# A change to a kernel

A Trainium2 kernel in raw Bass. Each change is traced through the code before it is run; then its result is given, and at the end why.

## The inputs

The reference program's inputs, by name, type and shape:

~~~text
x: float32 [8, 1024, 128]
adj: int32 [8, 1024, 1024]
L0_gnn_W: float32 [256, 128]
L0_gnn_b: float32 [128]
L1_gnn_Wqkv: float32 [384, 128]
L1_gnn_bqkv: float32 [384]
L1_gnn_Wo: float32 [128, 128]
L1_gnn_bo: float32 [128]
L1_gnn_ln1_g: float32 [128]
L1_gnn_ln1_b: float32 [128]
L1_gnn_W1: float32 [512, 128]
L1_gnn_b1: float32 [512]
L1_gnn_W2: float32 [128, 512]
L1_gnn_b2: float32 [128]
L1_gnn_ln2_g: float32 [128]
L1_gnn_ln2_b: float32 [128]
~~~

## The kernel

This version passes the check below. Parts that the changes do not touch are left out, as marked.

~~~python
import concourse.bass as bass
from concourse import mybir
from contextlib import ExitStack
fp32 = mybir.dt.float32
bf16 = mybir.dt.bfloat16
fp16 = mybir.dt.float16
i32 = mybir.dt.int32
ALU = mybir.AluOpType
ACT = mybir.ActivationFunctionType
AX = mybir.AxisListType
B, N, C = 8, 1024, 128
P = 128
T = N // P
HALF = N // 2
TH = T // 2
S = 25
LW = 32
DEST, COUNT = 25, 26
# ... lines 19 to 23 left out
MASKED = -float(2 ** 100)
# ... lines 25 to 31 left out
CW = N // CHUNKS
MAGIC = float(0x5F3759DF)
# ... lines 34 to 39 stand in the diff
FAR_AT = {0: [(0, 0), (1, 1)], 1: [(2, 0)], 2: [(3, 1), (4, 0)], 4: [(5, 1)], 5: [(6, 2)], 6: [(7, 2)]}
NEAR_AT = {17: [(0, 2), (1, 0)], 20: [(2, 2)], 21: [(3, 2)], 23: [(4, 2)], 24: [(5, 2), (6, 0)], 25: [(7, 2)]}
# ... lines 42 to 50 left out
MASK_AT = {7: 0, 9: 1, 11: 2, 13: 3, 15: 4, 17: 5, 19: 6, 21: 7}
AGGS = 4
# ... lines 53 to 59 stand in the diff
    def step(self, ins):
# ... lines 61 to 67 left out
def program(nc, x, adj, L0_W, L0_b, Wqkv, bqkv, Wo, bo, ln1_g, ln1_b, W1, b1, W2, b2, ln2_g, ln2_b, out):
    h_rows = nc.dram_tensor("h_rows", [B * (N + 1), C], fp32).ap()
    lists = [nc.dram_tensor("neighbour_lists%d" % k, [N, LW], i32).ap() for k in range(2)]
    pooled = [nc.dram_tensor("pooled_rows%d" % k, [N, C], fp32).ap() for k in range(2)]
    ctx = ExitStack()
    with ctx:
        def sb(name, shape, dt=fp32):
            return ctx.enter_context(nc.sbuf_tensor(name, shape, dt))
        def sem(name):
            return ctx.enter_context(nc.semaphore(name))
        identf = sb("identf", [P, P])
        identb = sb("identb", [P, P], bf16)
        negident = sb("negident", [P, P], bf16)
        before = sb("before", [P, P], bf16)
# ... lines 82 to 87 left out
        level = sb("level", [P, COUNT])
# ... lines 89 to 91 left out
        woT = sb("woT", [P, C])
# ... lines 93 to 95 left out
        bias_t = sb("bias_tiles", [P, 3, C], bf16)
# ... lines 97 to 99 left out
        bvc = sb("bvc", [P, 1])
        b1c = sb("b1c", [P, FC])
        g1c = sb("g1c", [P, 2])
        xh = sb("xh", [P, T, C])
        adj_t = sb("adj_t", [P, 2, N], i32)
        adj_m = sb("adj_m", [P, N], i32)
        keys = sb("keys", [P, T, N], fp16)
        vals = sb("vals", [P, T, LW], fp16)
# ... lines 108 to 113 stand in the diff
        abovesum = sb("abovesum", [P, COUNT], bf16)
# ... lines 115 to 118 left out
        crowded_i = sb("crowded_i", [1, 1], i32)
        lsorted = sb("lsorted", [P, 2, T, LW], i32)
        nba = sb("nb_low", [P, 2, NA, C])
        nbb = sb("nb_high", [P, S - NA, C])
        agg = sb("agg", [P, AGGS, C])
# ... lines 124 to 131 left out
        ag = sb("ag", [P, T, C])
# ... lines 133 to 162 left out
        bv_wide = wstage[:, 2944:3072]
        stage_b2 = wstage[:, 3072:3200]
        zero_rows = wstage[0:B, 3712:3840]
# ... lines 166 to 169 left out
        s_setup = sem("setup")
        s_setup_dve = sem("setup_dve")
        s_w_in = sem("w_in")
        s_wT_ready = sem("wT_ready")
# ... lines 174 to 181 stand in the diff
        s_adj_in1 = sem("adj_in1")
# ... lines 183 to 185 left out
        s_x_in = sem("x_in")
        s_rstd1 = sem("rstd1")
        s_h_ready = sem("h_ready")
        s_h_rows_out = sem("h_rows_out")
# ... lines 190 to 197 left out
        s_pool = [sem("pool%d" % t) for t in range(T)]
        s_more = [[sem("more%d_%d" % (f, t)) for t in range(T)] for f in range(B)]
        s_pooled = sem("pooled")
        s_pooled_out = [sem("pooled_out%d" % k) for k in range(AGGS)]
        s_hl_in = sem("hl_in")
        s_ag_in = sem("ag_in")
# ... lines 204 to 219 left out
        s_largest = sem("largest")
# ... lines 221 to 256 left out
        def live(g):
            return 0 <= g < B
        def rows_of(t):
            return t.rearrange("(t p) c -> p t c", p=P)
        def graph(t, g):
            return rows_of(t[g, :, :])
# ... lines 263 to 269 left out
        def projected(a, g, h, f):
            if a == 0:
                return queries_of(g, f, h)
            cols = slice(h * HALF, (h + 1) * HALF)
# ... lines 274 to 276 left out
        def closing(s, n, late, early):
            pairs = []
            for h in range(2):
                if live(s - 1) and not (s == B and h == 0) and n in late[h]:
                    pairs.append((s - 1, h, late[h]))
# ... lines 282 to 287 stand in the diff
                spans.append(nba[:, i % 2, lo:min(hi, NA), :])
            if hi > NA:
                spans.append(nbb[:, max(lo, NA) - NA:hi - NA, :])
            return spans
        with nc.Block() as block:
            @block.sync
            def _(sp):
                def load_list_tile(l, t):
                    i = l * T + t
                    if i >= 2:
                        sp.wait_ge(s_adj_used, i - 1)
                    sp.dma_start(adj_t[:, t % 2, :], adj[l, t * P:(t + 1) * P, :]).then_inc(ADJ[t % 2], 16)
                def load_shift(g, qh):
                    sp.wait_ge(s_nflag, g + 1)
                    wide = sp.value_load(nflag_i[0:1, g % 2:g % 2 + 1], min_val=0, max_val=1)
                    with sp.If(wide > 0):
                        sp.wait_ge(s_gshift, 4 * g + 2 * qh + 2)
                        for h in range(HEADS):
                            q = queries_of(h // GROUP, g, qh)
                            at = h % GROUP * SPAN + (D - first_row(h) % SPAN)
                            sp.dma_start(q[at:at + 1, :], shf[h * TH:(h + 1) * TH, :]).then_inc(s_shift_in, 16)
                    with sp.Else():
                        sp.sem_inc(s_shift_in, 16 * HEADS)
                def turn_values(f, hg):
                    sp.wait_ge(s_v_sb, 2 * f + 2)
                    if f:
                        sp.wait_ge(s_pv, STEPS * f - (0 if hg else T))
                    for a in range(GROUP):
                        at = a * SPAN
                        h = hg * GROUP + a
                        sp.dma_start(va[0:P - at, hg, a, :, :], v_rows[at:P, h, :, :]).then_inc(VA[hg], 16)
                        if a:
                            sp.dma_start(va[P - at:P, hg, a, :, :], v_rows[0:at, h, :, :]).then_inc(VA[hg], 16)
                def sent(f):
                    for k in range(AGGS):
                        sp.wait_ge(s_pooled_out[k], 16 * T // AGGS * f)
                def store_half(p, h):
                    sp.wait_ge(s_out_ready, 2 * p + h + 1)
                    k = slice(h * TH, (h + 1) * TH)
                    sp.dma_start(graph(out, p)[:, k, :], y2[:, k, :]).then_inc(s_out_stored, 16)
                def store_h_rows(l):
                    sp.wait_ge(s_h_ready, T * (l + 1))
                    if l == 0:
                        sp.wait_ge(s_zero_out, 16)
                    sp.dma_start(rows_of(table(l)), xh[:, :, :]).then_inc(s_h_rows_out, 16)
                def load_x1_half(f, h):
                    k = slice(h * TH, (h + 1) * TH)
                    sp.dma_start(x1[:, f % 2, k, :], graph(x, f)[:, k, :]).then_inc(s_x1_in, 16)
                for s in range(-3, B + 1):
                    g, p, f, r, l = s, s - 1, s + 1, s + 2, s + 3
# ... lines 338 to 356 stand in the diff
                        sent(f + 1)
                        if f:
                            sp.wait_ge(s_aT_ready, 2 * f)
# ... lines 360 to 384 stand in the diff
            @block.gpsimd
            def _(pool):
                pool.memset(identf[:, :], 0.0)
# ... lines 388 to 391 left out
                pool.memset(zero_rows, 0.0)
                pool.memset(head_sum[:, :, :], 1.0).then_inc(s_setup, 1)
                pool.wait_ge(s_setup, 1)
                for mat, v in ((identf, 1.0), (identb, 1.0), (negident, MASKED)):
# ... lines 396 to 403 left out
                pool.iota(level_i[:, :], pattern=[[1, COUNT]], base=0, channel_multiplier=0).then_inc(s_setup, 1)
                pool.wait_ge(s_setup, 2)
# ... lines 406 to 410 left out
                pool.memset(v_rows[:, :, :, :], 1.0).then_inc(s_setup, 1)
                def load_lists(r):
                    pool.wait_ge(s_lists_out, 16 * T * (r + 1))
                    k = r % 2
                    pool.dma_start(lsorted[:, k, :, :], rows_of(lists[k])).then_inc(s_lists_in, 16)
                def scatter_lists(r):
                    pool.wait_ge(s_ranks, 2 * (r + 1))
                    k = r % 2
                    for t in range(T):
                        pool.indirect_dma_start(out=lists[k][:, :], out_offset=bass.IndirectOffsetOnAxis(ap=rank_i[:, t:t + 1], axis=0),
                                                in_=lst[:, t, :], in_offset=None).then_inc(s_lists_out, 16)
                def send(f, t):
                    pool.wait_ge(s_pooled, f * T + t + 1)
                    k = f % 2
                    pool.indirect_dma_start(out=pooled[k][:, :], out_offset=bass.IndirectOffsetOnAxis(ap=lsorted[:, k, t, DEST:DEST + 1], axis=0),
                                            in_=agg[:, t % AGGS, :], in_offset=None).then_inc(s_pooled_out[t % AGGS], 16)
                def gather_tile(f, t):
# ... lines 428 to 433 stand in the diff
                            if k in (lo, NA) and k >= NA and i >= 1:
                                pool.wait_ge(s_pooled, i)
                            dst = nba[:, i % 2, k, :] if k < NA else nbb[:, k - NA, :]
                            pool.indirect_dma_start(out=dst, out_offset=None, in_=h_rows[0:(f + 1) * (N + 1), :],
                                                    in_offset=bass.IndirectOffsetOnAxis(ap=lsorted[:, f % 2, t, k:k + 1], axis=0)).then_inc(landed, 16)
                    def further(lo, cuts):
                        with pool.If(n > lo):
# ... lines 441 to 469 stand in the diff
                pool.wait_ge(s_h2_ready, 2 * B)
                nc.gpsimd.tensor_tensor(x1[:, (B - 1) % 2, :, :], x1[:, (B - 1) % 2, :, :], rows[:, B2R:B2R + 1, :].to_broadcast([P, T, C]), ALU.add).then_inc(s_x1b, 1)
                for k in range(AGGS):
                    pool.wait_ge(s_pooled_out[k], 16 * T // AGGS * B)
            @block.vector
            def _(dve):
# ... lines 476 to 483 left out
                def inverse_roots(mv, w, tiles=(0, T)):
# ... lines 485 to 493 left out
                    for _ in range(3):
                        ch.link(nc.vector.tensor_tensor(w[:, 3, :], w[:, 2, :], w[:, 2, :], ALU.mult))
                        ch.link(nc.vector.tensor_tensor(w[:, 3, :], w[:, 3, :], w[:, 1, :], ALU.mult))
                        ch.link(nc.vector.scalar_tensor_tensor(out=w[:, 2, :], in0=w[:, 3, :], scalar=1.5, in1=w[:, 2, :],
                                                               op0=ALU.subtract, op1=ALU.mult))
                    ch.step(nc.vector.tensor_scalar(w[:, 4, :], w[:, 2, :], -1.0, None, ALU.mult))
                    return nc.vector.tensor_tensor(w[:, 3, :], mv[:, :, 0], w[:, 2, :], ALU.mult)
                def setup():
                    nc.vector.memset(lst[:, :, :], 0)
                    nc.vector.memset(cb[:, :], 0.0).then_inc(s_setup_dve, 1)
                    dve.wait_ge(s_setup, 2)
                    nc.vector.tensor_copy(prio[:, :], adj_m[:, :])
                    nc.vector.tensor_copy(level[:, :], level_i[:, :]).then_inc(s_setup_dve, 1)
                    dve.wait_ge(s_setup_dve, 2)
# ... lines 508 to 521 stand in the diff
                    ch.link(nc.vector.tensor_tensor(stage_rows, stage_rows, stage_part[:, 0, :, :], ALU.subtract))
# ... lines 523 to 525 left out
                    ch.link(nc.vector.tensor_scalar(diag1[:, :], identf[:, :], g1c[:, 0:1], None, ALU.mult))
                    dve.wait_ge(s_b1_ready, 1)
                    nc.vector.tensor_tensor(b1c[:, :], b1c[:, :], m[:, 0, 0:FC], ALU.add).then_inc(s_bias_ready, 1)
                def list_tile(l, t):
                    dve.wait_ge(ADJ[t % 2], 16 * (TH * l + t // 2 + 1))
                    nc.vector.scalar_tensor_tensor(out=keys[:, t, :], in0=adj_t[:, t % 2, :], scalar=0.0, in1=prio[:, :],
                                                   op0=ALU.not_equal, op1=ALU.mult).then_inc(s_adj_used, 1)
                    dve.wait_ge(s_adj_used, l * T + t + 1)
                    for c in range(CHUNKS):
                        ch.step(nc.vector.max(cand[:, t, 8 * c:8 * c + 8], keys[:, t, c * CW:(c + 1) * CW]))
                def merge_pair(t0):
# ... lines 537 to 551 left out
                def find_crowded():
                    eighth = cand[:, :, :].rearrange("p t (c k) -> p t c k", k=8)[:, :, :, 7]
                    ch.link(nc.vector.tensor_reduce(full[:, 1:1 + T], eighth, AX.X, ALU.max))
                    nc.vector.tensor_reduce(full[:, 0:1], full[:, 1:1 + T], AX.X, ALU.max).then_inc(s_full_ready, 1)
                def crowded_tiles(r):
# ... lines 557 to 572 left out
                def make_lists(r):
                    ch.link(nc.vector.tensor_scalar(rprod[:, :, 0:S], vals[:, :, 0:S], 0.0, None, ALU.is_gt))
                    ch.link(nc.vector.tensor_reduce(cnt[:, :], rprod[:, :, 0:S], AX.X, ALU.add))
                    levels = level[:, :].rearrange("p (a v) -> p a v", a=1).to_broadcast([P, T, COUNT])
                    counts = cnt[:, :].rearrange("p (t a) -> p t a", a=1).to_broadcast([P, T, COUNT])
                    ch.step(nc.vector.tensor_tensor(above[:, :, :], counts, levels, ALU.is_gt))
                    ch.link(nc.vector.tensor_tensor(onehot[:, :, :], counts, levels, ALU.is_equal))
                    ch.link(nc.vector.tensor_reduce(rprod[:, 0, :], above[:, :, :].rearrange("p t v -> p v t"), AX.X, ALU.add))
                    nc.vector.tensor_copy(abovesum[:, :], rprod[:, 0, :]).then_inc(s_rank_in, 1)
                    if r:
                        dve.wait_ge(s_lists_out, 16 * T * r)
                    ch.step(nc.vector.tensor_scalar(lst[:, :, 0:S], vals[:, :, 0:S], -1.0, float(N + r * (N + 1)), ALU.mult, ALU.add))
                    ch.step(nc.vector.tensor_copy(lst[:, :, DEST:DEST + 1], node_i[:, :].rearrange("p (t a) -> p t a", a=1)))
                    nc.vector.tensor_copy(lst[:, :, COUNT:COUNT + 1], cnt[:, :].rearrange("p (t a) -> p t a", a=1)).then_inc(s_ranks, 1)
                def list_ranks(r):
                    dve.wait_ge(s_rank_counts, r + 1)
                    dve.wait_ge(s_ranks, 2 * r + 1)
                    ch.settle()
# ... lines 591 to 596 stand in the diff
                    if t == 0:
                        dve.wait_ge(s_lists_in, 16 * (f + 1))
# ... lines 599 to 612 stand in the diff
                            with dve.Else():
                                dve.wait_ge(s_more[f][t], 16 * (hi - lo))
                                for v in slots_of(t, i, lo, hi):
                                    fold(v)
                                if many > ch.n - at:
                                    dve.sem_inc(s_chain, many - (ch.n - at))
                            ch.n = at + many
                        else:
# ... lines 621 to 632 stand in the diff
                    ch.settle()
                    dve.sem_inc(s_pooled, 1)
                def context(g, u):
# ... lines 636 to 641 left out
                    nc.vector.tensor_tensor(o, c[:, :, :, 0:D], rd, ALU.mult).then_inc(s_ctxn, 1)
                def residual(p, halves):
                    for h in halves:
                        dve.wait_ge(s_proj_ready, 2 * p + h + 1)
                        k = slice(h * TH, (h + 1) * TH)
                        nc.vector.scalar_tensor_tensor(out=y[:, k, :], in0=h2[:, p % 2, k, :], scalar=0.0,
                                                       in1=m[:, h, :].rearrange("p (t c) -> p t c", t=TH), op0=ALU.max, op1=ALU.add).then_inc(s_y_ready, 1)
# ... lines 649 to 652 left out
                    for t in range(*tiles):
                        nc.vector.tensor_scalar(y[:, t, :], y[:, t, :], nw3[:, 4, t:t + 1], nw3[:, 3, t:t + 1], ALU.mult, ALU.add).then_inc(s_n_ready, 1)
                def finish(p, h):
# ... lines 656 to 662 left out
                    dve.wait_ge(s_qk_ready, 4 * min(p + 2, B))
                    if p:
                        dve.wait_ge(s_out_stored, 32 * p)
                    for t in range(*tiles):
                        nc.vector.tensor_scalar(y2[:, t, :], ffn(t), nw4[:, 4, t:t + 1], nw4[:, 3, t:t + 1], ALU.mult, ALU.add).then_inc(s_ffn_used, 1)
# ... lines 668 to 670 left out
                    nc.vector.tensor_tensor(y2[:, k, :], y2[:, k, :], x1[:, p % 2, k, :], ALU.add).then_inc(s_out_ready, 1)
                def first_norm(l):
                    dve.wait_ge(s_x_in, 16 * (l + 1))
                    moments(lambda t: xh[:, t, :], st1, mv1)
                    inverse_roots(mv1, nw1).then_inc(s_rstd1, 1)
                def linear(f):
                    dve.wait_ge(s_x1_in, 32 * (f + 1))
                    for h in range(2):
                        dve.wait_ge(s_lin_ready, 2 * f + h + 1)
                        v = x1[:, f % 2, h * TH:(h + 1) * TH, :]
                        nc.vector.scalar_tensor_tensor(out=v, in0=m[:, h, :].rearrange("p (t c) -> p t c", t=TH), scalar=0.0, in1=v,
                                                       op0=ALU.max, op1=ALU.add).then_inc(s_lin_used, 1)
# ... lines 683 to 689 left out
                def largest(f, j):
                    a, h = PROJECTIONS[j]
                    dve.wait_ge(s_qk_sb, 8 * f + 2 * j + 2)
                    nc.vector.tensor_reduce(amax[:, a, h:h + 1], m[:, PROJ_BANK[j], :], AX.X, ALU.max, apply_absolute_value=True).then_inc(s_largest, 1)
                def products(f):
                    dve.wait_ge(s_largest, 4 * f + 4)
                    ch.link(nc.vector.tensor_reduce(pmax[:, :], amax[:, :, :], AX.X, ALU.max))
                    ch.link(nc.vector.tensor_tensor(pmax[:, :], pmax[:, :], bqk_abs[:, :, 0], ALU.add))
                    nc.vector.tensor_tensor(prod[:, :], pmax[:, 0:1], pmax[:, 1:2], ALU.mult).then_inc(s_prod_ready, 1)
                def flag(f):
                    dve.wait_ge(s_flag_row, f + 1)
                    ch.link(nc.vector.tensor_reduce(nflag[0:1, :], m[0:1, 2, 0:HEADS], AX.X, ALU.max))
                    nc.vector.tensor_scalar(nflag_i[0:1, f % 2:f % 2 + 1], nflag[0:1, :], SAFE, None, ALU.is_gt).then_inc(s_nflag, 1)
                def wide_maxima(g, qh):
# ... lines 704 to 707 left out
                    with dve.If(wide > 0):
                        for i in range(count):
                            dve.wait_ge(s_gscores, at + i + 1)
                            nc.vector.tensor_reduce(shift[:, i:i + 1], sc[:, 2 * (i % 2):2 * (i % 2) + 2, :].rearrange("p a n -> p (a n)"),
                                                    AX.X, ALU.max).then_inc(s_gmax, 1)
                        dve.wait_ge(s_gmax, at + count)
                        nc.vector.tensor_scalar(shift[:, :], shift[:, :], -1.0, None, ALU.mult).then_inc(s_gshift, 1)
# ... lines 715 to 718 left out
                        dve.sem_inc(s_gshift, 2)
# ... lines 720 to 728 stand in the diff
                    if live(r):
                        find_crowded()
                        crowded_tiles(r)
                        make_lists(r)
                    if live(f):
                        pool_tile(f, 4)
                    if live(p):
                        residual(p, (1,) if s == B else (0, 1))
                    if live(f):
# ... lines 738 to 746 stand in the diff
                        pool_tile(f, 6)
# ... lines 748 to 759 stand in the diff
                    if live(f):
                        pool_tile(f, 7)
                    if live(p) and s < B:
# ... lines 763 to 769 left out
                    if s == B - 1:
# ... lines 771 to 789 stand in the diff
                    if live(g):
# ... lines 791 to 820 stand in the diff
            @block.scalar
            def _(act):
                def load_weights():
# ... lines 824 to 826 left out
                    act.dma_start(wstage[:, 3 * C:4 * C], Wo[:, :]).then_inc(s_w_in, 16)
# ... lines 828 to 833 stand in the diff
                        act.dma_start(stage_rows[:, j, :], v.rearrange("(a n) -> a n", a=1).to_broadcast([P, C])).then_inc(s_w_in, 16)
                    act.dma_start(stage_b2, b2.rearrange("(a n) -> a n", a=1).to_broadcast([P, C])).then_inc(s_w_in, 16)
                    act.wait_ge(s_setup, 3)
# ... lines 837 to 843 left out
                        act.dma_start(b1c[:, j:j + 1], b1[j * C:(j + 1) * C].rearrange("(p a) -> p a", a=1)).then_inc(s_w_in, 16)
# ... lines 845 to 851 stand in the diff
                        act.wait_ge(s_wT_ready, 1)
# ... lines 853 to 855 left out
                    nc.scalar.activation(woT[:, :], sc[:, 0, 3 * C:4 * C], ACT.Copy).then_inc(s_wT_sb, 1)
# ... lines 857 to 892 left out
                def first_norm(l, t):
                    if t == 0:
                        act.wait_ge(s_rstd1, l + 1)
                    nc.scalar.activation(xh[:, t, :], xh[:, t, :], ACT.Relu, bias=nw1[:, 3, t:t + 1], scale=nw1[:, 4, t:t + 1]).then_inc(s_h_ready, 1)
# ... lines 897 to 907 left out
                def value_rows(f, h):
# ... lines 909 to 911 left out
                        act.wait_ge(s_va_in1, VA_LOADS * f)
# ... lines 913 to 918 stand in the diff
                for s in range(-3, B + 1):
                    g, p, f, r, l = s, s - 1, s + 1, s + 2, s + 3
                    for n in range(STEPS):
# ... lines 922 to 934 left out
                        for e, h, at in closing(s, n, HID_AT, EARLY_HID_AT):
                            for k, bank in at[n]:
# ... lines 937 to 943 stand in the diff
                            if n in (18, 19):
# ... lines 945 to 960 left out
            def _(pe):
# ... lines 962 to 967 left out
                def transposes(bank, src, done):
                    refill(bank)
                    for t in range(TH):
                        last = nc.tensor.transpose(m[:, bank, t * C:(t + 1) * C], src[:, t, :], identf[:, :])
                    last.then_inc(done, 1)
                def setup():
                    pe.wait_ge(s_w_in, W_LOADS)
                    pe.wait_ge(s_setup, 3)
                    for g in range(3):
                        for j in range(4):
                            k = 4 * g + j
                            last = nc.tensor.transpose(sc[:, g, j * C:(j + 1) * C], wstage[:, k * C:(k + 1) * C], identf[:, :])
# ... lines 980 to 982 left out
                        last = nc.tensor.matmul(m[:, 0, c:c + 1], stage_w1[:, c * P:(c + 1) * P], g1c[:, 1:2], start=True, stop=True)
# ... lines 984 to 991 stand in the diff
                    refill(bank)
# ... lines 993 to 1027 left out
                def wide_pass(g, qh):
# ... lines 1029 to 1047 left out
                    nc.tensor.transpose(sc[0:count, 0, 0:P], shift[:, :], identf[:, :]).then_inc(s_gshift_row, 1)
# ... lines 1049 to 1073 left out
                def contexts(i):
# ... lines 1075 to 1077 left out
                    if i == 0:
                        pe.wait_ge(s_setup_dve, 1)
# ... lines 1080 to 1131 left out
                def linear(f, h):
                    refill(h)
                    bias_rows(h, L0B)
                    pe.wait_ge(s_hT_sb, 2 * f + h + 1)
                    pe.wait_ge(s_aT_sb, 2 * f + h + 1)
                    for t in range(TH):
                        cols = slice((h * TH + t) * P, (h * TH + t + 1) * P)
                        o = m[:, h, t * C:(t + 1) * C]
                        nc.tensor.matmul(o, hT[:, cols], w_l0[:, 0, :], start=False, stop=False)
                        last = nc.tensor.matmul(o, aT[:, cols], w_l0[:, 1, :], start=False, stop=(t == TH - 1))
                    last.then_inc(s_lin_ready, 1)
                    freed[h] = (s_lin_used, 2 * f + h + 1)
# ... lines 1144 to 1170 left out
                for s in range(-3, B + 1):
                    g, p, f, r, l = s, s - 1, s + 1, s + 2, s + 3
                    for n in range(STEPS):
# ... lines 1174 to 1203 left out
                        if live(r):
                            full_at, counts_at = rank_steps(r)
                            if n == full_at:
# ... lines 1207 to 1209 left out
                                nc.tensor.transpose(m[0:1, bank, 0:P], full[:, 0:1], identf[:, :]).then_inc(s_full_rows, 1)
# ... lines 1211 to 1213 left out
                        if live(f):
# ... lines 1215 to 1221 left out
                                freed[bank] = (s_near_ready, T * f + kt + 1)
# ... lines 1223 to 1228 stand in the diff
                                linear(f, n - 21)
# ... lines 1230 to 1262 left out
~~~

## The check

Each version is built for the chip and then run in the instruction-level simulator with its race detector on. The run must end, and the outputs must be finite and agree with the reference within bounds. A version can fail by a data race, a semaphore race, a deadlock, NaN or inf, wrong values, a read of memory that it has not written, or a refusal by the build. The simulator fills memory that was never written with NaN and refuses most reads of bytes that still belong to an earlier tile.

## Change 1, to the kernel above

~~~diff
--- before.py
+++ after.py
@@ -34,6 +34,7 @@
 NA = 13
 BASE = [16, 11, 10, 9, 8, 7, 6, 5]
 CUTS = [[18, 20, S], [12, S], [11, S], [10, S], [9, S], [8, S], [7, S], [6, S]]
+FIRST = 5
 L0B, BO, B12 = range(3)
 G2, B2R = range(2)
 PROJECTIONS = [(0, 0), (1, 0), (1, 1), (0, 1)]
@@ -53,7 +54,15 @@
 def rank_bank(r):
     return 0 if r == 2 else 2
 def rank_steps(r):
-    return (9, 12) if r == 2 else (3, 7)
+    return (11, 14) if r == 2 else (3, 7)
+def base_of(f, t):
+    return max(BASE[t], FIRST + 1) if f == 0 else BASE[t]
+def cuts_of(f, t):
+    return [c for c in CUTS[t] if c > base_of(f, t)]
+def least(f):
+    return FIRST if f == 0 else 0
+def tile_landings(f, t):
+    return base_of(0, t) + BASE[t] * f
 class Chain:
     def __init__(self, eng, sem):
         self.eng, self.sem, self.n = eng, sem, 0
@@ -108,6 +117,7 @@
         cand = sb("cand", [P, T, CHUNKS * 8], fp16)
         left = sb("left", [P, 2, CHUNKS * 8], fp16)
         lst = sb("lst", [P, T, LW], i32)
+        first_lst = sb("first_lists", [P, T, FIRST], i32)
         rank_i = sb("rank_i", [P, T], i32)
         onehot = sb("onehot", [P, T, COUNT], bf16)
         above = sb("above", [P, T, COUNT], bf16)
@@ -174,8 +184,8 @@
         s_wT_sb = sem("wT_sb")
         s_b1_ready = sem("b1_ready")
         s_bias_ready = sem("bias_ready")
-        s_bv_wide = sem("bv_wide")
-        s_bv_ready = sem("bv_ready")
+        s_first_lists = sem("first_lists")
+        s_first_pooled = sem("first_pooled")
         s_zero_out = sem("zero_out")
         s_chain = sem("dve_chain")
         s_adj_in0 = sem("adj_in0")
@@ -282,6 +292,8 @@
             if s == B - 1 and n in early:
                 pairs.append((s, 0, early))
             return pairs
+        def first_slots(t):
+            return nba[:, t // 2 % 2, t % 2 * FIRST:(t % 2 + 1) * FIRST, :]
         def slots_of(t, i, lo, hi):
             spans = []
             if lo < NA:
@@ -338,19 +350,33 @@
                     if live(g):
                         load_shift(g, 0)
                         turn_values(g, 1)
-                    if live(l):
+                    if l == 0:
+                        sp.dma_start(xh[:, :, :], graph(x, 0)).then_inc(s_x_in, 16)
+                        load_list_tile(0, 0)
+                        load_list_tile(0, 1)
+                        sp.wait_ge(s_setup, 1)
+                        sp.dma_start(h_rows.rearrange("(b n) c -> b n c", b=B)[:, N, :], zero_rows).then_inc(s_zero_out, 16)
+                        load_list_tile(0, 2)
+                        load_list_tile(0, 3)
+                        store_h_rows(0)
+                        load_list_tile(0, 4)
+                        load_list_tile(0, 5)
+                    elif live(l):
                         load_list_tile(l, 0)
                         load_list_tile(l, 1)
-                        if l:
-                            sp.wait_ge(s_h_rows_out, 16 * l)
+                        sp.wait_ge(s_h_rows_out, 16 * l)
                         sp.dma_start(xh[:, :, :], graph(x, l)).then_inc(s_x_in, 16)
                     if live(f):
                         if f:
                             sp.wait_ge(s_hT_ready, 2 * f)
                         sp.dma_start(hl[:, :, :], rows_of(table(f))).then_inc(s_hl_in, 16)
-                    late = live(f) and not live(g)
-                    if live(l):
-                        for t in range(2, 4 if late else 6):
+                    late = s == -1
+                    if late:
+                        load_list_tile(l, 2)
+                        load_x1_half(f, 0)
+                        load_x1_half(f, 1)
+                    elif live(l) and l:
+                        for t in range(2, 6):
                             load_list_tile(l, t)
                     if live(f):
                         k = f % 2
@@ -360,25 +386,24 @@
                         sp.dma_start(ag[:, :, :], rows_of(pooled[k])).then_inc(s_ag_in, 16)
                     if live(p):
                         store_half(p, 0)
-                    if live(f):
+                    if live(f) and f:
                         load_x1_half(f, 0)
                     if live(g):
                         load_shift(g, 1)
                     if live(p):
                         store_half(p, 1)
-                    if live(f):
+                    if live(f) and f:
                         load_x1_half(f, 1)
                     if live(l) and l:
                         store_h_rows(l)
                     if late:
+                        load_list_tile(l, 3)
                         load_list_tile(l, 4)
+                        turn_values(f, 0)
                         load_list_tile(l, 5)
-                        turn_values(f, 0)
                     if live(l):
                         load_list_tile(l, 6)
                         load_list_tile(l, 7)
-                    if l == 0:
-                        store_h_rows(l)
                     if live(g) and live(f):
                         turn_values(f, 0)
                 sp.wait_ge(s_out_stored, 32 * B)
@@ -428,6 +453,8 @@
                     i = f * T + t
                     n = pool.value_load(lsorted[0:1, f % 2, t, COUNT:COUNT + 1], min_val=0, max_val=S)
                     def gather(lo, hi, landed):
+                        if lo < NA and i < 2:
+                            pool.wait_ge(s_first_pooled, 6 + 2 * i)
                         for k in range(lo, hi):
                             if k == lo and k < NA and i >= 2:
                                 pool.wait_ge(s_pooled, i - 1)
@@ -441,29 +468,45 @@
                             gather(lo, cuts[0], s_more[f][t])
                             if len(cuts) > 1:
                                 further(cuts[0], cuts[1:])
-                    gather(0, BASE[t], s_pool[t])
-                    further(BASE[t], CUTS[t])
+                    gather(least(f), base_of(f, t), s_pool[t])
+                    further(base_of(f, t), cuts_of(f, t))
+                def gather_first(t):
+                    pool.wait_ge(s_first_lists, t // 2 + 1)
+                    if t >= 4:
+                        pool.wait_ge(s_first_pooled, t - 3)
+                    for k in range(FIRST):
+                        pool.indirect_dma_start(out=first_slots(t)[:, k, :], out_offset=None, in_=h_rows[0:N + 1, :],
+                                                in_offset=bass.IndirectOffsetOnAxis(ap=first_lst[:, t, k:k + 1], axis=0)).then_inc(s_pool[t], 16)
+                pool.wait_ge(s_zero_out, 16)
+                pool.wait_ge(s_h_rows_out, 16)
+                for t in range(6):
+                    gather_first(t)
                 scatter_lists(0)
+                gather_first(6)
+                gather_first(7)
                 load_lists(0)
                 for f in range(B):
                     pool.wait_ge(s_lists_in, 16 * (f + 1))
                     pool.wait_ge(s_h_rows_out, 16 * (f + 1))
-                    if f == 0:
-                        pool.wait_ge(s_zero_out, 16)
                     for t in range(T):
                         gather_tile(f, t)
                         if t >= 2:
                             send(f, t - 2)
-                        if t == T - 2 and f + 1 < B:
+                        if t == T - 2 and 0 < f < B - 1:
                             scatter_lists(f + 1)
                         if t == T - 2 and f >= 1:
                             k = (f - 1) % 2
                             pool.wait_ge(s_h2_ready, 2 * f)
                             nc.gpsimd.tensor_tensor(x1[:, k, :, :], x1[:, k, :, :], rows[:, B2R:B2R + 1, :].to_broadcast([P, T, C]), ALU.add).then_inc(s_x1b, 1)
+                    if f == 0:
+                        send(0, T - 2)
+                        send(0, T - 1)
+                        scatter_lists(1)
+                        load_lists(1)
+                        continue
                     if f + 1 < B:
                         for k in range(AGGS):
-                            if f:
-                                pool.wait_ge(s_pooled_out[k], 16 * T // AGGS * f)
+                            pool.wait_ge(s_pooled_out[k], 16 * T // AGGS * f)
                         load_lists(f + 1)
                     send(f, T - 2)
                     send(f, T - 1)
@@ -508,14 +551,14 @@
                 def bias_tiles():
                     dve.wait_ge(s_w_in, W_LOADS)
                     dve.wait_ge(s_setup, 3)
-                    nc.vector.tensor_scalar(bv_wide, identf[:, :], 0.0, bvc[:, 0:1], ALU.mult, ALU.add).then_inc(s_bv_wide, 1)
+                    nc.vector.tensor_scalar(bv_wide, identf[:, :], 0.0, bvc[:, 0:1], ALU.mult, ALU.add).then_inc(s_setup_dve, 1)
                     ch.link(nc.vector.tensor_tensor(stage_rows[:, B12, :], stage_rows[:, B12, :], stage_b2, ALU.add))
                     ch.link(nc.vector.tensor_reduce(packed[:, :], head_sum[:, :, :].rearrange("p h g -> p g h"), AX.X, ALU.add))
                     rows_in = packed[:, :].rearrange("p (a g) -> p a g", a=1).to_broadcast([P, 2, 2])
                     ch.link(nc.vector.tensor_tensor(bqk_abs[:, :, :], bqk[:, :, :], rows_in, ALU.mult))
                     ch.link(nc.vector.tensor_reduce(pmax[:, :], bqk_abs[:, :, :], AX.X, ALU.max, apply_absolute_value=True))
                     ch.link(nc.vector.tensor_copy(bqk_abs[:, :, 0], pmax[:, :]))
-                    dve.wait_ge(s_bv_ready, 1)
+                    dve.wait_ge(s_b1_ready, 2)
                     ch.link(nc.vector.tensor_tensor(stage_rows[:, BO, :], stage_rows[:, BO, :], m[:, 1, 0:C], ALU.add))
                     ch.link(nc.vector.tensor_copy(stage_part[:, 0, :, :], stage_rows))
                     ch.link(nc.vector.tensor_copy(bias_t[0:1, :, :], stage_part[0:1, 0, :, :]))
@@ -591,6 +634,18 @@
                     ch.link(nc.vector.tensor_tensor(rprod[:, :, :], m[:, rank_bank(r), 0:T * COUNT].rearrange("p (t v) -> p t v", t=T), onehot[:, :, :], ALU.mult))
                     ch.link(nc.vector.tensor_reduce(cnt[:, :], rprod[:, :, :], AX.X, ALU.add))
                     nc.vector.tensor_copy(rank_i[:, :], cnt[:, :]).then_inc(s_ranks, 1)
+                def first_lists(t0):
+                    nc.vector.tensor_scalar(first_lst[:, t0:t0 + 2, :], vals[:, t0:t0 + 2, 0:FIRST], -1.0, float(N), ALU.mult, ALU.add).then_inc(s_first_lists, 1)
+                def pool_first(t0):
+                    for t in (t0, t0 + 1):
+                        dve.wait_ge(s_pool[t], 16 * FIRST)
+                        nc.vector.tensor_reduce(y[:, t, :], first_slots(t).rearrange("p k c -> p c k"), AX.X, ALU.max).then_inc(s_first_pooled, 1)
+                def join_first():
+                    dve.wait_ge(s_ag_in, 16)
+                    dve.wait_ge(s_first_pooled, T)
+                    for h in range(2):
+                        k = slice(h * TH, (h + 1) * TH)
+                        nc.vector.tensor_tensor(ag[:, k, :], ag[:, k, :], y[:, k, :], ALU.max).then_inc(s_first_pooled, 1)
                 def pool_tile(f, t):
                     i = f * T + t
                     a = agg[:, t % AGGS, :]
@@ -599,14 +654,14 @@
                     n = dve.value_load(lsorted[0:1, f % 2, t, COUNT:COUNT + 1], min_val=0, max_val=S)
                     if i >= AGGS:
                         dve.wait_ge(s_pooled_out[t % AGGS], 16 * (i // AGGS))
-                    dve.wait_ge(s_pool[t], 16 * BASE[t] * (f + 1))
+                    dve.wait_ge(s_pool[t], 16 * tile_landings(f, t))
                     def fold(v):
                         ch.link(nc.vector.tensor_reduce(aggx[:, :], v.rearrange("p k c -> p c k"), AX.X, ALU.max))
                         ch.link(nc.vector.tensor_tensor(a, a, aggx[:, :], ALU.max))
                     def further(level):
-                        lo, hi = BASE[t], CUTS[t][level]
+                        lo, hi = base_of(f, t), cuts_of(f, t)[level]
                         at = ch.n
-                        if level + 1 < len(CUTS[t]):
+                        if level + 1 < len(cuts_of(f, t)):
                             with dve.If(n > hi):
                                 further(level + 1)
                             many, ch.n = ch.n - at, at
@@ -621,12 +676,12 @@
                             dve.wait_ge(s_more[f][t], 16 * (hi - lo))
                             for v in slots_of(t, i, lo, hi):
                                 fold(v)
-                    first, *rest = slots_of(t, i, 0, BASE[t])
+                    first, *rest = slots_of(t, i, least(f), base_of(f, t))
                     ch.link(nc.vector.tensor_reduce(a, first.rearrange("p k c -> p c k"), AX.X, ALU.max))
                     for v in rest:
                         fold(v)
                     at = ch.n
-                    with dve.If(n > BASE[t]):
+                    with dve.If(n > base_of(f, t)):
                         further(0)
                     with dve.Else():
                         dve.sem_inc(s_chain, ch.n - at)
@@ -720,9 +775,80 @@
                 setup()
                 for s in range(-3, B + 1):
                     g, p, f, r, l = s, s - 1, s + 1, s + 2, s + 3
+                    if s == -3:
+                        first_norm(0)
+                        for t in range(0, T, 2):
+                            list_tile(0, t)
+                            list_tile(0, t + 1)
+                            merge_pair(t)
+                            first_lists(t)
+                            if t == 4:
+                                pool_first(0)
+                        continue
+                    if s == -2:
+                        find_crowded()
+                        crowded_tiles(0)
+                        make_lists(0)
+                        pool_first(2)
+                        list_ranks(0)
+                        pool_first(4)
+                        bias_tiles()
+                        list_tile(1, 0)
+                        first_norm(1)
+                        list_tile(1, 1)
+                        merge_pair(0)
+                        pool_first(6)
+                        list_tile(1, 2)
+                        list_tile(1, 3)
+                        merge_pair(2)
+                        list_tile(1, 4)
+                        pool_tile(0, 0)
+                        list_tile(1, 5)
+                        merge_pair(4)
+                        pool_tile(0, 1)
+                        list_tile(1, 6)
+                        pool_tile(0, 2)
+                        list_tile(1, 7)
+                        merge_pair(6)
+                        continue
+                    if s == -1:
+                        pool_tile(0, 3)
+                        find_crowded()
+                        pool_tile(0, 4)
+                        crowded_tiles(1)
+                        make_lists(1)
+                        pool_tile(0, 5)
+                        list_ranks(1)
+                        pool_tile(0, 6)
+                        pool_tile(0, 7)
+                        list_tile(2, 0)
+                        first_norm(2)
+                        join_first()
+                        linear(0)
+                        list_tile(2, 1)
+                        merge_pair(0)
+                        largest(0, 0)
+                        largest(0, 1)
+                        list_tile(2, 2)
+                        largest(0, 2)
+                        largest(0, 3)
+                        products(0)
+                        flag(0)
+                        list_tile(2, 3)
+                        merge_pair(2)
+                        pool_tile(1, 0)
+                        list_tile(2, 4)
+                        pool_tile(1, 1)
+                        list_tile(2, 5)
+                        merge_pair(4)
+                        pool_tile(1, 2)
+                        list_tile(2, 6)
+                        list_tile(2, 7)
+                        merge_pair(6)
+                        continue
                     if live(g):
                         wide_maxima(g, 0)
-                    if live(f) and g:
+                    if live(f):
                         pool_tile(f, 3)
                     if live(p):
                         context(p, 3)
@@ -738,9 +864,6 @@
                         pool_tile(f, 5)
                     if live(r):
                         list_ranks(r)
-                    if s == -2:
-                        first_norm(0)
-                        bias_tiles()
                     if live(l):
                         list_tile(l, 0)
                     if live(f):
@@ -748,12 +871,9 @@
                     if live(g):
                         context(g, 0)
                     if live(l):
-                        if l:
-                            first_norm(l)
+                        first_norm(l)
                         list_tile(l, 1)
                         merge_pair(0)
-                    late = live(f) and not live(g)
-                    if live(l) and not late:
                         list_tile(l, 2)
                         list_tile(l, 3)
                         merge_pair(2)
@@ -771,19 +891,9 @@
                         residual(g, (0,))
                     if live(f):
                         linear(f)
-                    if late:
-                        list_tile(l, 2)
-                        list_tile(l, 3)
-                        largest(f, 0)
-                        largest(f, 1)
-                        merge_pair(2)
-                        largest(f, 2)
-                        largest(f, 3)
-                        products(f)
-                        flag(f)
                     if live(r):
                         pool_tile(r, 0)
-                    if live(l) and not late:
+                    if live(l):
                         list_tile(l, 4)
                     if live(r):
                         pool_tile(r, 1)
@@ -791,30 +901,24 @@
                         context(g, 2)
                     if s == B - 1:
                         finish(g, 0)
-                    if live(f) and not late:
+                    if live(f):
                         largest(f, 0)
-                    if live(l) and not late:
+                    if live(l):
                         list_tile(l, 5)
-                    if live(f) and not late:
+                    if live(f):
                         largest(f, 1)
-                    if live(l) and not late:
+                    if live(l):
                         merge_pair(4)
-                    if live(f) and not late:
+                    if live(f):
                         largest(f, 2)
-                    if live(l) and not late:
+                    if live(l):
                         list_tile(l, 6)
-                    if live(f) and not late:
+                    if live(f):
                         largest(f, 3)
                         products(f)
                         flag(f)
                     if live(r):
                         pool_tile(r, 2)
-                    if late:
-                        list_tile(l, 4)
-                        list_tile(l, 5)
-                        merge_pair(4)
-                        pool_tile(r, 3)
-                        list_tile(l, 6)
                     if live(l):
                         list_tile(l, 7)
                         merge_pair(6)
@@ -828,6 +932,7 @@
                     for j in range(FC):
                         act.dma_start(wstage[:, (4 + j) * C:(5 + j) * C], W1[j * C:(j + 1) * C, :]).then_inc(s_w_in, 16)
                     act.dma_start(wstage[:, 8 * C:12 * C], W2[:, :]).then_inc(s_w_in, 16)
+                def load_vectors():
                     for j, v in ((G2, ln2_g), (B2R, ln2_b)):
                         act.dma_start(rows[:, j, :], v.rearrange("(a n) -> a n", a=1).to_broadcast([P, C])).then_inc(s_w_in, 16)
                     for j, v in ((L0B, L0_b), (BO, bo), (B12, ln1_b)):
@@ -845,7 +950,6 @@
                     for j, v in ((0, ln1_g), (1, ln1_b)):
                         act.dma_start(g1c[:, j:j + 1], v.rearrange("(p a) -> p a", a=1)).then_inc(s_w_in, 16)
                     act.dma_start(bvc[:, :], bqkv[2 * C:3 * C].rearrange("(p a) -> p a", a=1)).then_inc(s_w_in, 16)
-                    act.dma_start(h_rows.rearrange("(b n) c -> b n c", b=B)[:, N, :], zero_rows).then_inc(s_zero_out, 16)
                 def setup():
                     act.wait_ge(s_setup, 3)
                     for a in range(2):
@@ -913,6 +1017,9 @@
                     nc.scalar.activation(v_rows[:, :, h * TH:(h + 1) * TH, 0:D].rearrange("p g t d -> p t g d"),
                                          m[:, h, :].rearrange("p (t g d) -> p t g d", t=TH, d=D), ACT.Copy).then_inc(s_v_sb, 1)
                 load_weights()
+                for t in range(T):
+                    first_norm(0, t)
+                load_vectors()
                 setup()
                 act.wait_ge(s_setup_dve, 2)
                 load_mask_tile(0)
@@ -937,7 +1044,7 @@
                                 hidden(e, h * FC + k, bank)
                         if live(f) and n in MASK_AT:
                             mask_tile(f, MASK_AT[n])
-                        if live(l) and n in (22, 23):
+                        if live(l) and l and n in (22, 23):
                             for t in range((n - 22) * TH, (n - 21) * TH):
                                 first_norm(l, t)
                         if live(f):
@@ -984,8 +1091,8 @@
                     last.then_inc(s_b1_ready, 1)
                     freed[0] = (s_bias_ready, 1)
                 def value_bias():
-                    pe.wait_ge(s_bv_wide, 1)
-                    nc.tensor.matmul(m[:, 1, 0:C], bv_wide, woT[:, :], start=True, stop=True).then_inc(s_bv_ready, 1)
+                    pe.wait_ge(s_setup_dve, 3)
+                    nc.tensor.matmul(m[:, 1, 0:C], bv_wide, woT[:, :], start=True, stop=True).then_inc(s_b1_ready, 1)
                     freed[1] = (s_bias_ready, 1)
                 def count_edges(f, kt, bank, half, counts):
                     pe.wait_ge(s_m1_ready, T * f + (T if half else max(kt + 1, TH)))
@@ -1223,6 +1330,8 @@
                             if n == 20:
                                 pe.wait_ge(s_ag_in, 16 * (f + 1))
                                 for h in range(2):
+                                    if f == 0:
+                                        pe.wait_ge(s_first_pooled, T + 1 + h)
                                     transposes(h, ag[:, h * TH:(h + 1) * TH, :], s_aT_ready)
                                     freed[h] = (s_aT_sb, 2 * f + h + 1)
                             if n in (21, 22):
~~~

### Trace

1. Hunks, in order.
- Constants: `FIRST = 5`, `base_of`, `cuts_of`, `least`, `tile_landings`; `rank_steps(2)` moves from (9, 12) to (11, 14), still on m bank 0.
- `first_lst` added, 8·5·4 = 160 bytes per partition.
- `s_bv_wide`, `s_bv_ready` leave; `s_first_lists`, `s_first_pooled` come. The semaphore total is unchanged.
- `first_slots`: slots 0 to 9 of `nba`.
- SP: graph 0's x, lists, zero rows and `store_h_rows(0)` move early; s = -1 is reordered.
- Pool: `gather_first`, waits on `s_first_pooled`, a special tail for f = 0.
- DVE: the `s_setup_dve` and `s_b1_ready` reuse, `first_lists`, `pool_first`, `join_first`, written-out schedules for s = -3, -2, -1.
- ACT: `first_norm(0, t)` before `load_vectors`; the zero-row DMA leaves.
- PE: `value_bias` semaphores, and a wait on `s_first_pooled` at n = 20.

2. Reused semaphores. `s_setup_dve` gets 1 from the `cb` memset, 2 from `level`, 3 from `bv_wide`, all on DVE, and DVE waits for 2 before the third. PE's `pe.wait_ge(s_setup_dve, 3)` can be met only by the third. `s_b1_ready` gets its two increments from PE; DVE's wait for 2 needs both, and its later wait for 1 already holds. Closed.

3. Zero rows. Is `zero_rows` written when SP sends it? `pool.memset(zero_rows, 0.0)` comes before the `head_sum` memset that carries the first `s_setup` increment. The Trainium skill's GPSIMD reference has each Q7 core take instruction N+1 after its share of N, and completion join all eight cores. `s_setup` at 1 therefore covers `zero_rows`. SP's `store_h_rows(0)` and Pool both wait for `s_zero_out` 16. No load is printed into columns 3712 to 3839.

4. Start order. DVE `first_norm(0)` needs only `s_x_in` 16. ACT issues weight loads, then eight `first_norm(0, t)` after `s_rstd1` 1, giving `s_h_ready` 8. SP loads list 2 after `s_adj_used` 1 and list 3 after 2, then stores h rows, then lists 4 and 5. DVE tiles 0 to 3 need none of the store. `pool_first(0)` follows tile 5, which needs the store issued; the store needs only ACT. ACT's loop skips l = 0 through `live(l) and l`, so `s_h_ready` is not doubled. No cycle.

5. `first_lists` reads. Are `vals[..., 0:5]` final, and landed, straight after `merge_pair`? That body is left out. `cand` has eight maxima per chunk, so the five largest of a row are always candidates, and `crowded_tiles` cannot change a correct top five. As to the read after write on DVE, the skill's Vector page says DRAIN does not protect it. A top-25 selection by eights must consume the first eight before finding the next ones, so the leading group is waited for inside `merge_pair`, if it works by rounds; only the last group could be outstanding. The exact ending is unprinted. The arithmetic matches `lst`: `N - val`, with r = 0, and val 0 gives row N, a zero row inside `h_rows[0:N + 1]`.

6. `nba` reuse. Tiles 0, 1, 4, 5 use half 0; 2, 3, 6, 7 use half 1, at slots 0:5 or 5:10, below `NA` = 13. `gather_first(4)` waits for `s_first_pooled` 1, when tile 0 is reduced; t = 7 waits for 4, when tile 3 is. Ordinary tile i = 0 writes slots 5 to 12 of half 0 after `6 + 0` (tiles 0 to 5 reduced); i = 1 waits for 8. `pool_first` runs in order 0, 2, 4, 6, so counts name the right tiles.

7. `s_pool[t]`. Can later gathers meet `dve.wait_ge(s_pool[t], 16 * FIRST)`? Tile 0's later gathers come after count 6, tile 1 and onward after 8, so that wait has passed. Totals: tile 0, f = 0: 5 + (16 - 5) = 16; tile 7: 5 + (6 - 5) = 6, `tile_landings` = 6; f = 1: 6 + 5 = 11. Tile 7's cuts become [25], tile 6 keeps [7, 25]. Both engines use `cuts_of`, so `s_more` agrees, 16·19 for tile 7. `slots_of(t, i, 5, base)` is non-empty everywhere, since `base_of` is at least 6.

8. Values. Slots 5 to 24 are pooled in sorted order, scattered through `DEST`, and read back into `ag` in node order; `y[:, t, :]` is in node order too. `join_first` takes the maximum after `s_ag_in` 16 and count 8. PE's transposes wait for 9 and 10. Rows are Relu outputs, so zero padding is neutral. `y` is otherwise used by `residual`, first at s >= 1; its declaration, and any alias, is left out.

9. Pool f = 0. Before `scatter_lists(0)`, tiles 0 to 5 need `s_first_pooled` up to 2, given in s = -3. `scatter_lists(0)` needs `s_ranks` 2; DVE's `pool_first(2)` before it needs gathers 2 and 3, already issued. Tile 6 needs count 3 and tile 7 needs 4, both from `pool_first(2)`. Then gathers 0 and 1 need 6 and 8, from `pool_first(4)` and `(6)`, both ahead of `pool_tile(0, 0)`. The tail sends tiles 6 and 7 (`s_pooled` 7 and 8) and then scatters list 1 at `s_ranks` 4, which `list_ranks(1)` gives before `pool_tile(0, 6)`. `load_lists(1)` fills `lsorted` half 1 for the first time, so the dropped `pooled_out` wait protects nothing there. For f = 1 the scatter at t = 6 and the load with waits of 32 are as before.

10. s = -2. `bias_tiles` still follows `list_ranks(0)`, so PE meets the same order. List 1 loads: SP's tiles 0 to 5 need only earlier uses; `store_h_rows(1)` needs ACT at n = 22 and 23, fed by `first_norm(1)`, which precedes list tile 6 on DVE. xh is reloaded after `s_h_rows_out` 16. Closed.

11. s = -1. SP: lists 0 and 1, x, hl, then list 2 (i = 18, `s_adj_used` 17), met by DVE's `list_tile(2, 0)`. x1 halves and `sent(1)` follow (32 on each semaphore, two sends per slot), then ag. DVE reaches `join_first` after `list_tile(2, 0)`, so the ag load is released. PE's n = 3 and 7 rank work needs nothing behind that list load; hl was issued before it. List 3 (count 18, from tile 1) follows `store_h_rows(2)`; DVE wants it only after `flag(0)`. `turn_values(0, 0)` needs `s_v_sb` 2, and list 5 waits behind it; DVE before `list_tile(2, 5)` does all of `linear`, `largest` and `flag`, so no printed part of the value path waits on that tile. `pool_tile(1, 3)` moves to s = 0 and is run there, once.

12. `rank_steps(2)`. On DVE `list_ranks(2)` precedes `context(0, 0)`. Could PE, now getting to n = 14, need the context bank emptied first? The context steps are left out. `STEPS` minus `T` in `turn_values` shows units of T = 8 steps; if the bank is single and the context lag is 4 or 5 steps, n = 14 would be too late where n = 12 was not. Nothing printed shows that, and bank 0 in `NEAR_AT` starts at 17, after 14. Left as a residual risk.

13. Weighing. No printed line gives a fault. Residual risks are the unseen alias of `y` and the context lag at n = 14. The riskiest new access is the early `nba` slot reuse, closed by `pool.wait_ge(s_first_pooled, 6 + 2 * i)` and the `t - 3` wait. The forecast is a pass.

Verdict before the run: it passes the check (chance of passing: 77 in 100).

### Result

The version passed the check. It also gave the right result on a Trainium2 chip.

## Why change 1 passed

A near version failed with a semaphore race:

~~~text
SemaphoreRace: DVE (I-10050) waits for semaphore $152 more2_0 >= 32, which can be met by Pool (I-2651) (incremented it to 16), Pool (I-2654) (incremented it to 32) and also by Pool (I-2660) (incremented it to 48), Pool (I-2663) (incremented it to 64): on hardware the wait may pass after either.
~~~

From that version to this one:

~~~diff
--- before.py
+++ after.py
@@ -660,5 +660,5 @@
                         ch.link(nc.vector.tensor_tensor(a, a, aggx[:, :], ALU.max))
                     def further(level):
-                        lo, hi = ([base_of(f, t)] + cuts_of(f, t))[level:level + 2]
+                        lo, hi = base_of(f, t), cuts_of(f, t)[level]
                         at = ch.n
                         if level + 1 < len(cuts_of(f, t)):
~~~

The most fragile place is the rewritten pooling in `further`, where Pool and DVE must agree about one counting semaphore per tile, `s_more[f][t]`. Pool adds 16 per gathered slot, in bursts cut at `cuts_of(f, t)`. DVE takes only one branch that folds, an `Else` or, at the last cut, the body of the innermost `If`, and there waits once, for `16 * (hi - lo)`.

`lo, hi = base_of(f, t), cuts_of(f, t)[level]` keeps `lo` at the base. The wait thus equals the total of every burst up to `hi`, and the same `lo` makes `slots_of` fold all those slots. For tile 0 of f = 2, base 16 and cuts 18, 20, 25 give 32, 64 and 144.

The near version moved `lo` up to the previous cut. Its level 1 spans 18 to 20 and waits for 32 although Pool has then added 64. That fits the message: 16 and 32 likely from slots 16 and 17, 48 and 64 from slots 18 and 19. The first pair can release a wait meant for the second. That level would also leave slots 16 and 17 unfolded; wrong values from this are not run.

The rule, that a wait must name a total which cannot be reached without the needed increments, comes from the code's counting and the message. The first-five path holds on printed waits: `s_first_pooled` guards the shared `nba` halves, and `tile_landings` counts the five earlier landings within its total.

The trace in hindsight. The forecast was right. Steps 6 and 7 decided it, with the `nba` reuse and the `s_pool` counts.

Step 7 settled `s_more` with "Both engines use `cuts_of`"; it never tested that DVE's `lo` stays at the base for tiles of several cuts, which is where the near version broke.

Step 9 is false in "the dropped `pooled_out` wait": before the change `if f:` already skipped that wait at f = 0, so nothing was dropped there.

Step 4 is too narrow in "the store needs only ACT": `store_h_rows(0)` also waits for `s_zero_out` 16, and SP reaches it only after list 3, which needs `s_adj_used` 2 from DVE. None of these waits needs the store, so its finding of no cycle stands.

Step 5 rested on the unprinted `merge_pair`, step 8 on the unseen declaration of `y`, and step 12 on guessed context steps. The result shows that none of these stopped the simulated run, and the chip gave the right result.

To carry over. When a producer lands slots in nested bursts on one semaphore and the consumer takes one branch with a single wait, check at every level that the wait counts from the base and that the folded slots span the same range.
